# A change to a kernel

A Trainium2 kernel in raw Bass. Each change is traced through the code before it is run; then its result is given, and at the end why.

## The inputs

From the reference program:

~~~python
kernel_name = 'mk_flamingo_gated_d2_seqx_r8_74a391'
~~~

The reference program's inputs, by name, type and shape:

~~~text
x: float32 [8, 128, 128]
ctx_1024: float32 [8, 120, 128]
g_xattn: float32 [2]
g_ffn: float32 [2]
L0_xattn_ln_gamma: float32 [128]
L0_xattn_ln_beta: float32 [128]
L0_xattn_w_q: float32 [128, 1024]
L0_xattn_w_kv: float32 [128, 2048]
L0_xattn_w_out: float32 [1024, 128]
L0_xattn_b_out: float32 [128]
L0_xattn_gate: float32 [1]
L0_ffn_gate_w: float32 [128, 8]
L0_ffn_gate_b: float32 [8]
L0_ffn_w1: float32 [8, 128, 256]
L0_ffn_b1: float32 [8, 256]
L0_ffn_w2: float32 [8, 256, 128]
L0_ffn_b2: float32 [8, 128]
L1_xattn_Wq: float32 [128, 128]
L1_xattn_bq: float32 [128]
L1_xattn_Wk: float32 [128, 128]
L1_xattn_bk: float32 [128]
L1_xattn_Wv: float32 [128, 128]
L1_xattn_bv: float32 [128]
L1_ffn_Wr1: float32 [128, 32]
L1_ffn_br1: float32 [32]
L1_ffn_Wr2: float32 [32, 8]
L1_ffn_br2: float32 [8]
L1_ffn_Ws1: float32 [128, 512]
L1_ffn_bs1: float32 [512]
L1_ffn_Ws2: float32 [512, 128]
L1_ffn_bs2: float32 [128]
L1_ffn_We1: float32 [8, 128, 512]
L1_ffn_be1: float32 [8, 512]
L1_ffn_We2: float32 [8, 512, 128]
L1_ffn_be2: float32 [8, 128]
~~~

## The kernel

This version passes the check below. Parts that the changes do not touch are left out, as marked.

~~~python
import concourse.bass as bass
from concourse import mybir
from contextlib import ExitStack
F32 = mybir.dt.float32
F32R = mybir.dt.float32r
U32 = mybir.dt.uint32
ALU = mybir.AluOpType
ACT = mybir.ActivationFunctionType
AX = mybir.AxisListType.X
BANKS = 8
EPS = 1e-5
CUR=[None]; REC=[]
def _m(nc,dst,l,r,**k):
    REC.extend([CUR[0]]); return nc.tensor.matmul(dst,l,r,**k)
def _t(nc,*a,**k):
    REC.append(CUR[0]); return nc.tensor.transpose(*a,**k)
def flamingo_kernel(nc: bass.Bass, t, out: bass.AP):
    B, TOK, C = t["x"].shape
    SK = t["ctx_1024"].shape[1]
    INNER = t["L0_xattn_w_q"].shape[1]
    DH = 64
    H = INNER // DH
    CH = INNER // 128
    N = B * TOK
    HALF = N // 2
    HB = B // 2
    KHALF = HB * SK
    SCALE0 = float(DH) ** -0.5
    SCALE1 = float(C) ** -0.5
    E = t["L0_ffn_w1"].shape[0]
    HID0 = t["L0_ffn_w1"].shape[2]
    HC0 = HID0 // 128
    HID1 = t["L1_ffn_We1"].shape[2]
    HC1 = HID1 // 128
    R1 = t["L1_ffn_Wr1"].shape[1]
    HG = 4
    GROUPS = H // HG
    STEPS = B * GROUPS
    LT, LPV, LY = 3, 4, 7
    X0, X0N = "x", "x normed"
    schedule = []
    def expert_units(n, p):
        count = E if n == 1 else E + 1
        return [(n, p, (e if n == 1 else (e - 1) % count)) for e in range(count)]
    def route_items(n, p):
        return [("logits", n, p), ("top", n, p), ("weights", n, p), ("wT", n, p), ("b2", n, p)]
    def norm_items(n, p):
        return [("stats", n, p), ("xhat", n, p), ("xT", n, p)]
    units = expert_units(1, 0) + expert_units(1, 1) + expert_units(3, 0) + expert_units(3, 1)
    unit_at = {unit: u for u, unit in enumerate(units)}
    chunks_of = {1: HC0, 3: HC1}
    def add_units(mine, between):
        rest = list(between)
        def some():
            if rest:
                schedule.extend(rest.pop(0))
        for n, p, e in mine:
            u = unit_at[(n, p, e)]
            schedule.extend(("up", n, p, e, c) for c in range(chunks_of[n]))
            some()
            if u:
                schedule.append(("down", *units[u - 1]))
            some()
        return rest
    def one_by_one(items):
        return [[item] for item in items]
    schedule += [("ctxT", 0), ("split", "w_v", 0), ("split", "w_v", 1), ("ctxT", 1)]
    schedule += [("v0", 0, 0), ("v0", 0, 1), ("stats", X0, 0), ("v0", 1, 0), ("v0", 1, 1)]
    schedule += [("split", "w_k", 0), ("xhat", X0, 0), ("stats", X0, 1), ("v0", 2, 0), ("v0", 2, 1)]
    schedule += [("stats", X0N, 0), ("split", "w_k", 1), ("xhat", X0, 1), ("v0", 3, 0), ("v0", 3, 1)]
    schedule += [("cols",), ("xhat", X0N, 0), ("stats", X0N, 1), ("v0", 4, 0), ("v0", 4, 1)]
    schedule += [("split", "w_q", 0), ("xhat", X0N, 1), ("split", "w_q", 1)]
    schedule += [("v0", b, p) for b in range(5, B) for p in range(2)]
    for c in range(CH):
        schedule += [("k0", c, p) for p in range(2)]
        schedule += {3: [("xT", 0, 0)], 4: [("xT", 0, 1)], 5: [("xbias", 0)]}.get(c, [])
    for c in range(CH):
        schedule += [("q0", c, p) for p in range(2)]
        if c == CH - 2:
            schedule.append(("attend", 0))
    beside = norm_items(1, 0) + route_items(1, 0)
    first_done = HB * GROUPS - 1 + LY + 1
    tail = expert_units(1, 0)[:3]
    for i in range(1, STEPS + LY):
        schedule.append(("attend", i))
        if i in (6, 8, 10, 12):
            schedule.append(("split", "w1", (i - 6) // 2))
        if i >= first_done and beside:
            schedule.append(beside.pop(0))
        if i > STEPS and i % 2 == 0:
            add_units([tail.pop(0)], [])
    n_tail = 3 - len(tail)
    rest = add_units(expert_units(1, 0)[n_tail:], one_by_one(
        norm_items(1, 1) + route_items(1, 1) + [("k1", 0), ("v1", 0), ("k1", 1), ("v1", 1)]))
    attend1 = {p: norm_items(2, p) + [("q1", p), ("s1", p), ("pT1", p), ("o1", p)] for p in range(2)}
    into_ff1 = {p: norm_items(3, p) + [("xbias", 3, p), ("r1", p)] + route_items(3, p) for p in range(2)}
    splits = [("split", "we1", e) for e in [E, *range(E)]]
    chain = rest + [[], []] + one_by_one(attend1[0] + into_ff1[0])
    rest = add_units(expert_units(1, 1), [splits[k:k + 1] + items for k, items in enumerate(chain)])
    rest = add_units(expert_units(3, 0), rest + one_by_one(attend1[1] + into_ff1[1]))
    add_units(expert_units(3, 1), rest)
    schedule.append(("down", *units[-1]))
    def by_scalar(item):
        if item[0] == "v0":
            return item[2] == 1 or item[1] <= 4
        return item[2] == 1
    fill_at = {}
    fills_of_bank = [0] * BANKS
    def plan(key, bank):
        fill_at[key] = (bank, fills_of_bank[bank])
        fills_of_bank[bank] += 1
    FILLS = ("ctxT", "cols", "v0", "k0", "xT", "q0", "logits", "wT", "b2", "k1", "v1", "q1", "s1", "pT1", "o1",
             "r1", "up")
    turn = 0
    for item in schedule:
        if item[0] in FILLS:
            plan(item, turn % 6)
            turn += 1
        elif item[0] == "down":
            plan(item, 6 + unit_at[item[1:]] % 2)
        elif item[0] == "attend":
            i = item[1]
            if i < STEPS:
                plan(("s0", i), i % 2)
            if 0 <= i - LT < STEPS:
                plan(("pT0", i - LT), 2 + i % 2)
            if 0 <= i - LPV < STEPS and (i - LPV) % 2:
                plan(("o0", i - LPV), 4 + (i - LPV) // 2 % 2)
            if 0 <= i - LY < STEPS and (i - LY) % GROUPS == GROUPS - 1:
                plan(("y0", (i - LY) // GROUPS), 6 + (i - LY) // GROUPS % 2)
    with ExitStack() as ctx:
        def sb(name, shape, dt=F32):
            return ctx.enter_context(nc.sbuf_tensor(f"{name}_sb", shape, dt))
        def sem(name):
            return ctx.enter_context(nc.semaphore(name))
        bank = [ctx.enter_context(nc.psum_tensor(f"bank{i}", [128, 512], F32)) for i in range(BANKS)]
        bank_full = [sem(f"bank_full{i}") for i in range(BANKS)]
        bank_read = [sem(f"bank_read{i}") for i in range(BANKS)]
        def ps(key):
            return bank[fill_at[key][0]]
        def full(key):
            return bank_full[fill_at[key][0]]
        def read(key):
            return bank_read[fill_at[key][0]]
        def wait_full(eng, key):
            b, n = fill_at[key]
            eng.wait_ge(bank_full[b], n + 1)
        def wait_read(eng, key):
            b, n = fill_at[key]
            eng.wait_ge(bank_read[b], n + 1)
        def open_bank(eng, key):
            b, n = fill_at[key]
            if n:
                eng.wait_ge(bank_read[b], n)
            return bank[b]
        x = sb("x", [128, B, C])
        ctx_tok = sb("ctx_tok", [SK, B, C])
        ctxT = sb("ctxT", [C, B * SK])
        xnT_hi, xnT_lo = sb("xnT_hi", [C, N], F32R), sb("xnT_lo", [C, N], F32R)
        xhat = sb("xhat", [128, B, C])
        xnT = sb("xnT", [C, N])
        w_q = sb("w_q", [C, INNER])
        w_kv = sb("w_kv", [C, 2 * INNER])
        w_out = sb("w_out", [128, CH, C])
# ... lines 165 to 174 left out
        ROW_G = ROW_BS1 + HC1
        ROWS = ROW_G + 5
# ... lines 177 to 189 left out
        minus_half = sb("minus_half", [128, B])
        stats = sb("stats", [128, B, 6])
        mv = sb("mv", [128, B, 2])
        veps = sb("veps", [128, B])
        rstd = sb("rstd", [128, B])
        logits = sb("logits", [128, B, E])
        probs = sb("probs", [128, B, E])
        small = sb("small", [128, B])
        small2 = sb("small2", [128, B])
        psum1 = sb("psum1", [128, B])
        top = sb("top", [128, B, 8])
        top_at = sb("top_at", [128, B, 8], U32)
        top_atf = sb("top_atf", [128, B, 8])
# ... lines 203 to 206 left out
        with ExitStack() as turn1:
            def sb1(name, shape, dt=F32):
                return turn1.enter_context(nc.sbuf_tensor(f"{name}_sb", shape, dt))
            ctxT_hi, ctxT_lo = sb1("ctxT_hi", [C, B * SK], F32R), sb1("ctxT_lo", [C, B * SK], F32R)
        w1_hi = sb("w1_hi", [C, E, HID0], F32R)
        w1_lo = sb("w1_lo", [C, E, HID0], F32R)
        with ExitStack() as turn1:
            w_q_hi, w_q_lo = sb1("w_q_hi", [C, INNER], F32R), sb1("w_q_lo", [C, INNER], F32R)
        negmax = sb("negmax", [128, 2, HG])
# ... lines 216 to 218 left out
        pT0_own = sb("pT0_own", [SK, 2, HG, 128])
        with ExitStack() as turn1:
            w_v_hi, w_v_lo = sb1("w_v_hi", [C, INNER], F32R), sb1("w_v_lo", [C, INNER], F32R)
            w_k_hi, w_k_lo = sb1("w_k_hi", [C, INNER], F32R), sb1("w_k_lo", [C, INNER], F32R)
        with ExitStack() as turn1:
            qT = sb1("qT", [128, CH, N])
            kT = sb1("kT", [128, CH, B * SK])
# ... lines 226 to 231 left out
        v1 = sb("v1", [SK, B, C])
        p1 = sb("p1", [128, B, SK])
        pT1 = sb("pT1", [SK, B, 128])
# ... lines 235 to 239 left out
        parts = {
            "w_v": (w_kv[:, INNER:], w_v_hi[:], w_v_lo[:]),
            "w_k": (w_kv[:, 0:INNER], w_k_hi[:], w_k_lo[:]),
            "w_q": (w_q[:], w_q_hi[:], w_q_lo[:]),
            "w1": tuple(w[:].rearrange("p e h -> p (e h)") for w in (w1, w1_hi, w1_lo)),
            "we1": tuple(w[:].rearrange("p e h -> p (e h)") for w in (we1, we1_hi, we1_lo)),
        }
        loaded = {}
        for name in ("ctx", "x", "w_v", "w_k", "w_q", "w_out", "cols", "w1", "w2", "we1", "we2", "wqkv1",
                     "router", "rows", "gates"):
            loaded[name] = sem(f"loaded_{name}")
# ... lines 251 to 271 left out
        router_exp = sem("router_exp")
        weights_ready = sem("weights_ready")
        stored = sem("stored")
        def half_of(p):
            return slice(HB * p, HB * (p + 1))
        def bcast_rows(src, rows):
            return src.rearrange("(a n) -> a n", a=1).partition_broadcast(rows)
        block = ctx.enter_context(nc.Block())
        LOAD_COUNT = {"cols": 8, "rows": 5, "gates": 3, "router": 5, "wqkv1": 3, "we1": 2, "we2": 2}
        def wait_loaded(eng, name):
            eng.wait_ge(loaded[name], 16 * LOAD_COUNT.get(name, 1))
        row = lambda v: v.rearrange("(a n) -> a n", a=1)
        @block.sync
        def _(sp):
            def load(dst, src, name):
                sp.dma_start(dst, src).then_inc(loaded[name], 16)
            load(ctx_tok[:], t["ctx_1024"].rearrange("b s c -> s b c"), "ctx")
            load(x[:], t["x"].rearrange("b s c -> s b c"), "x")
            load(w_kv[:, INNER:], t["L0_xattn_w_kv"][:, INNER:], "w_v")
            load(w_kv[:, 0:INNER], t["L0_xattn_w_kv"][:, 0:INNER], "w_k")
            load(w_q[:], t["L0_xattn_w_q"], "w_q")
            sp.wait_ge(zeroed, 1)
            load(col_rows[ROW_B1:ROW_BE1, :], t["L0_ffn_b1"].rearrange("e (k p) -> (e k) p", p=128), "cols")
            load(col_rows[ROW_BE1:ROW_BS1, :], t["L1_ffn_be1"].rearrange("e (k p) -> (e k) p", p=128), "cols")
            load(col_rows[ROW_BS1:ROW_G, :], t["L1_ffn_bs1"].rearrange("(k p) -> k p", p=128), "cols")
            load(col_rows[GAMMA:GAMMA + 1, :], row(t["L0_xattn_ln_gamma"]), "cols")
            load(col_rows[BETA:BETA + 1, :], row(t["L0_xattn_ln_beta"]), "cols")
            load(col_rows[BQ:BQ + 1, :], row(t["L1_xattn_bq"]), "cols")
            load(col_rows[BK:BK + 1, :], row(t["L1_xattn_bk"]), "cols")
            load(col_rows[BR1:BR1 + 1, 0:R1], row(t["L1_ffn_br1"]), "cols")
            load(gates[:, 0:2], bcast_rows(t["g_xattn"], 128), "gates")
            load(gates[:, 2:4], bcast_rows(t["g_ffn"], 128), "gates")
            load(gates[:, 4:5], bcast_rows(t["L0_xattn_gate"], 128), "gates")
            load(w_out[:], t["L0_xattn_w_out"].rearrange("(k p) c -> p k c", p=128), "w_out")
            load(w1[:], t["L0_ffn_w1"].rearrange("e c h -> c e h"), "w1")
            load(w2[:], t["L0_ffn_w2"].rearrange("e (k p) c -> p e k c", p=128), "w2")
            load(we2[:, 0:E], t["L1_ffn_We2"].rearrange("e (k p) c -> p e k c", p=128), "we2")
            load(we2[:, E], t["L1_ffn_Ws2"].rearrange("(k p) c -> p k c", p=128), "we2")
            wait_full(sp, ("s0", STEPS - 1))
            wait_full(sp, ("o0", STEPS - 1))
            load(we1[:, 0:E, :], t["L1_ffn_We1"].rearrange("e c h -> c e h"), "we1")
            load(we1[:, E, :], t["L1_ffn_Ws1"], "we1")
            wait_read(sp, ("down", *expert_units(3, 0)[-1]))
            sp.dma_start(out[0:HB].rearrange("b s c -> s b c"), x[:, 0:HB, :]).then_inc(stored, 16)
            for i in range(HB):
                sp.wait_ge(x_ready, i + 1)
                sp.dma_start(out[HB + i], x[:, HB + i, :]).then_inc(stored, 16)
            sp.wait_ge(stored, 16 * (1 + HB))
        @block.gpsimd
        def _(pool):
            nc.gpsimd.memset(col_rows[:], 0.0).then_inc(zeroed, 1)
            nc.gpsimd.memset(ident[:], 0.0).then_inc(pool_chain, 1)
            pool.wait_ge(pool_chain, 1)
            nc.gpsimd.affine_select(out=ident[:], in_=ident[:], compare_op=ALU.not_equal, fill=1.0,
                                    base=0, pattern=[[-1, 128]], channel_multiplier=1).then_inc(ident_ready, 1)
            nc.gpsimd.memset(minus_half[:], -0.5).then_inc(consts_ready, 1)
            for e in range(E):
                nc.gpsimd.memset(iota_e[:, e:e + 1], float(e)).then_inc(consts_ready, 1)
            pool.wait_ge(consts_ready, E + 1)
            def load(dst, src, name):
                pool.dma_start(dst, src).then_inc(loaded[name], 16)
            late = [
                (b_out_row[:], bcast_rows(t["L0_xattn_b_out"], 128), "rows"),
                (bv_row[:], bcast_rows(t["L1_xattn_bv"], SK), "rows"),
                (bs2_row[:], bcast_rows(t["L1_ffn_bs2"], 128), "rows"),
                (gate_b_row[:], bcast_rows(t["L0_ffn_gate_b"], 128), "rows"),
                (br2_row[:], bcast_rows(t["L1_ffn_br2"], 128), "rows"),
                (gate_w[:], t["L0_ffn_gate_w"], "router"),
                (wr1[:], t["L1_ffn_Wr1"], "router"),
                (wr2[:], t["L1_ffn_Wr2"], "router"),
                (b2_0[:], t["L0_ffn_b2"], "router"),
                (b2_1[:], t["L1_ffn_be2"], "router"),
                (wqkv1[:, 0], t["L1_xattn_Wq"], "wqkv1"),
                (wqkv1[:, 1], t["L1_xattn_Wk"], "wqkv1"),
                (wqkv1[:, 2], t["L1_xattn_Wv"], "wqkv1"),
            ]
            norms = splits = 0
            for item in schedule:
                if item[0] == "split":
                    splits += 1
                    if item[1] != "w_v":
                        raw, hi, lo = parts[item[1]]
                        at = slice(512 * item[2], 512 * (item[2] + 1))
                        pool.wait_ge(hi_ready, splits)
                        nc.gpsimd.tensor_tensor(lo[:, at], raw[:, at], hi[:, at].bitcast(F32), ALU.subtract) \
                            .then_inc(lo_ready_pool, 1)
                elif item[0] == "attend" and 0 <= item[1] - 1 < STEPS:
                    j = item[1] - 1
                    pool.wait_ge(recip_ready, j + 1)
                    nc.gpsimd.tensor_tensor(p0[:, j % 4], p0[:, j % 4], recip0[:, j % 2, :].unsqueeze(2)
                                            .broadcast_to([128, HG, SK]), ALU.mult).then_inc(probs_ready, 1)
                elif item[0] == "stats":
                    p = item[2]
                    bs = slice(HB * p, HB * (p + 1))
                    norms += 1
                    pool.wait_ge(var_ready, norms)
                    nc.gpsimd.tensor_tensor(rstd[:, bs], veps[:, bs], minus_half[:, bs], ALU.pow) \
                        .then_inc(rstd_ready, 1)
                    if norms == 4:
                        for dst, src, name in late:
                            load(dst, src, name)
        @block.scalar
        def _(act):
            def copy_out(key, dst, src):
                wait_full(act, key)
                nc.scalar.copy(dst, src).then_inc(read(key), 1)
            shifted = 0
            gates_done = False
            for item in schedule:
                kind = item[0]
                if kind == "split":
                    name, i = item[1:]
                    raw, hi, lo = parts[name]
                    at = slice(512 * i, 512 * (i + 1))
                    wait_loaded(act, name)
                    nc.scalar.copy(hi[:, at], raw[:, at]).then_inc(hi_ready, 1)
                elif kind == "v0" and by_scalar(item):
                    _, b, p = item
                    copy_out(item, v0[:, b, H // 2 * p:H // 2 * (p + 1), 0:DH],
                             ps(item)[0:SK, :].rearrange("p (h d) -> p h d", d=DH))
                elif kind == "k0" and item[2] == 1:
                    if not gates_done:
                        gates_done = True
                        wait_loaded(act, "gates")
                        nc.scalar.activation(tanhs[:], gates[:], ACT.Tanh).then_inc(tanh_ready, 1)
                    copy_out(item, kT[:, item[1], KHALF:2 * KHALF], ps(item)[:, 0:KHALF])
                elif kind == "q0" and item[2] == 1:
                    copy_out(item, qT[:, item[1], HALF:N], ps(item)[:, :])
                elif kind == "attend":
                    i = item[1]
                    j = i - LT
                    if 0 <= j < STEPS:
                        if j >= 4:
                            wait_full(act, ("o0", (j - 4) | 1))
                        copy_out(("pT0", j), pT0[j % 4],
                                 ps(("pT0", j))[0:SK, :].rearrange("p (h q) -> p h q", h=HG))
                    j = i - LPV
                    if 0 <= j < STEPS and j % 2:
                        b, half = j // GROUPS, (j % GROUPS) // 2
                        if b >= 2:
# ... lines 412 to 414 left out
                    if i < STEPS:
                        wait_read(act, ("s0", i))
                        nc.scalar.activation(p0[:, i % 4], p0[:, i % 4], ACT.Exp, scale=SCALE0) \
                            .then_inc(exps0_ready, 1)
                elif kind == "logits":
                    bs = half_of(item[2])
                    shifted += 1
                    act.wait_ge(router_in, shifted)
                    nc.scalar.activation(probs[:, bs], logits[:, bs], ACT.Exp).then_inc(router_exp, 1)
                elif kind == "top" and item[1] == 3:
                    bs = half_of(item[2])
                    shifted += 1
                    act.wait_ge(router_in, shifted)
                    nc.scalar.activation(small[:, bs], small2[:, bs], ACT.Exp, scale=0.5).then_inc(router_exp, 1)
                elif kind == "s1":
                    wait_read(act, item)
                    for b in range(HB * item[1], HB * (item[1] + 1)):
                        nc.scalar.activation(p1[:, b, :], p1[:, b, :], ACT.Exp, scale=SCALE1,
                                             accum_out=psum1[:, b:b + 1]).then_inc(probs1_ready, 1)
                elif kind == "pT1":
                    copy_out(item, pT1[:, half_of(item[1]), :],
                             ps(item)[0:SK, :].rearrange("p (b q) -> p b q", q=128))
                elif kind == "r1":
                    p = item[1]
                    wait_full(act, item)
                    nc.scalar.activation(r1T[:, HALF * p:HALF * (p + 1)], ps(item)[0:R1, :], ACT.Relu,
                                         bias=cols[0:R1, BR1:BR1 + 1]).then_inc(read(item), 1)
                elif kind == "up":
                    _, n, p, e, c = item
                    u = unit_at[(n, p, e)]
                    if u >= 2:
                        wait_full(act, ("down", *units[u - 2]))
                    wait_full(act, item)
                    if n == 1:
                        col = ROW_B1 + e * HC0 + c
                    else:
                        col = (ROW_BE1 + e * HC1 if e < E else ROW_BS1) + c
                    nc.scalar.activation(hT[:, u % 2, c, :], ps(item)[:, :], ACT.Relu if n == 1 else ACT.Silu,
                                         bias=cols[:, col:col + 1]).then_inc(read(item), 1)
        @block.vector
        def _(dve):
            chain = [0]
            def link(ins):
                chain[0] += 1
                ins.then_inc(dve_chain, 1)
                dve.wait_ge(dve_chain, chain[0])
            def copy_out(key, dst, src):
                wait_full(dve, key)
                nc.vector.tensor_copy(dst, src).then_inc(read(key), 1)
            def split_two(raw, hi, lo, signal):
                link(nc.vector.tensor_copy(hi, raw))
                nc.vector.tensor_tensor(lo, raw, hi.bitcast(F32), ALU.subtract).then_inc(signal, 1)
            def attend(i):
                if i < STEPS:
                    key = ("s0", i)
                    s = ps(key)[:, 0:HG * SK].rearrange("p (h k) -> p h k", h=HG)
                    wait_full(dve, key)
                    link(nc.vector.tensor_reduce(negmax[:, i % 2, :], s, AX, ALU.max))
                    if i >= 4:
                        wait_full(dve, ("pT0", i - 4))
                    nc.vector.tensor_tensor(p0[:, i % 4], s, negmax[:, i % 2, :].unsqueeze(2)
                                            .broadcast_to([128, HG, SK]), ALU.subtract).then_inc(read(key), 1)
                j = i - 1
                if 0 <= j < STEPS:
                    dve.wait_ge(exps0_ready, j + 1)
                    link(nc.vector.tensor_reduce(sum0[:, j % 2, :], p0[:, j % 4], AX, ALU.add))
                    if j >= 2:
                        dve.wait_ge(probs_ready, j - 1)
                    nc.vector.reciprocal(recip0[:, j % 2, :], sum0[:, j % 2, :]).then_inc(recip_ready, 1)
                j = i - LY
                if 0 <= j < STEPS and j % GROUPS == GROUPS - 1:
                    b = j // GROUPS
                    key = ("y0", b)
                    wait_full(dve, key)
                    nc.vector.scalar_tensor_tensor(out=x[:, b, :], in0=ps(key)[:, 0:C], scalar=gA[:, 0:1],
                                                   in1=x[:, b, :], op0=ALU.mult, op1=ALU.add) \
                        .then_inc(read(key), 1)
                    wait_read(dve, key)
            norms = 0
            exps = 0
            probs1 = 0
            splits = 0
            for item in schedule:
                kind = item[0]
                if kind == "ctxT":
                    at = slice(KHALF * item[1], KHALF * (item[1] + 1))
                    copy_out(item, ctxT[:, at], ps(item)[:, 0:KHALF])
                    wait_read(dve, item)
                    split_two(ctxT[:, at], ctxT_hi[:, at], ctxT_lo[:, at], ctx_split)
                    if item[1] == 1:
                        wait_loaded(dve, "x")
                elif kind == "split":
                    splits += 1
                    if item[1] == "w_v":
                        raw, hi, lo = parts[item[1]]
                        at = slice(512 * item[2], 512 * (item[2] + 1))
                        dve.wait_ge(hi_ready, splits)
                        nc.vector.tensor_tensor(lo[:, at], raw[:, at], hi[:, at].bitcast(F32), ALU.subtract) \
                            .then_inc(lo_ready_dve, 1)
                elif kind == "cols":
                    copy_out(item, cols[:], ps(item)[:, 0:ROWS])
                elif kind == "v0" and not by_scalar(item):
                    _, b, p = item
                    copy_out(item, v0[:, b, H // 2 * p:H // 2 * (p + 1), 0:DH],
                             ps(item)[0:SK, :].rearrange("p (h d) -> p h d", d=DH))
                elif kind == "k0" and item[2] == 0:
                    copy_out(item, kT[:, item[1], 0:KHALF], ps(item)[:, 0:KHALF])
                elif kind == "q0" and item[2] == 0:
                    copy_out(item, qT[:, item[1], 0:HALF], ps(item)[:, :])
                elif kind == "stats":
                    _, n, p = item
                    src = xhat if n == X0N else x
                    bs = half_of(p)
                    for b in range(bs.start, bs.stop):
                        last = nc.vector.bn_stats(stats[:, b, :], src[:, b, :])
                    link(last)
                    for b in range(bs.start, bs.stop):
                        last = nc.vector.bn_aggr(mv[:, b, :], stats[:, b, :])
                    link(last)
                    nc.vector.tensor_scalar(veps[:, bs], mv[:, bs, 1], EPS, None, ALU.add).then_inc(var_ready, 1)
                elif kind == "xhat":
                    _, n, p = item
                    src = xhat if n == X0N else x
                    norms += 1
                    dve.wait_ge(rstd_ready, norms)
                    for b in range(HB * p, HB * (p + 1)):
                        last = nc.vector.tensor_scalar(xhat[:, b, :], src[:, b, :], mv[:, b, 0:1],
                                                       rstd[:, b:b + 1], ALU.subtract, ALU.mult)
                    if n == X0:
                        link(last)
                    else:
                        last.then_inc(xhat_ready, 1)
                elif kind == "xT":
                    _, n, p = item
                    dst = xnT[:, HALF * p:HALF * (p + 1)]
                    wait_full(dve, item)
                    if n == 0:
                        wait_read(dve, ("cols",))
                        nc.vector.tensor_scalar(dst, ps(item)[:, :], cols[:, GAMMA:GAMMA + 1],
                                                cols[:, BETA:BETA + 1], ALU.mult, ALU.add).then_inc(read(item), 1)
                    else:
                        nc.vector.tensor_copy(dst, ps(item)[:, :]).then_inc(read(item), 1)
                    if n in split_turn:
                        wait_read(dve, item)
                        at = slice(HALF * p, HALF * (p + 1))
                        split_two(dst, xnT_hi[:, at], xnT_lo[:, at], x_split)
                elif kind == "xbias":
                    if item[1] == 0:
                        dve.wait_ge(tanh_ready, 1)
                        link(nc.vector.tensor_tensor(gA[:], tanhs[:, 0:1], tanhs[:, 4:5], ALU.mult))
                        wait_loaded(dve, "rows")
                        bias, gate, bs = b_out_row, gA[:, 0:1], slice(0, B)
                    else:
                        bias, gate, bs = bs2_row, tanhs[:, 3:4], half_of(item[2])
                    link(nc.vector.scalar_tensor_tensor(
                        out=x[:, bs], in0=bias[:].unsqueeze(1).broadcast_to([128, bs.stop - bs.start, C]),
                        scalar=gate, in1=x[:, bs], op0=ALU.mult, op1=ALU.add))
                elif kind == "attend":
                    attend(item[1])
                elif kind == "logits":
                    _, n, p = item
                    bs = half_of(p)
                    lg = ps(item)[:, 0:HB * E].rearrange("p (b e) -> p b e", e=E)
                    bias = (gate_b_row if n == 1 else br2_row)[:].unsqueeze(1).broadcast_to([128, HB, E])
                    wait_full(dve, item)
                    nc.vector.tensor_tensor(logits[:, bs], lg, bias, ALU.add).then_inc(read(item), 1)
                    wait_read(dve, item)
                    link(nc.vector.tensor_reduce(small[:, bs], logits[:, bs], AX, ALU.max))
                    nc.vector.tensor_tensor(logits[:, bs], logits[:, bs],
                                            small[:, bs].unsqueeze(2).broadcast_to([128, HB, E]),
                                            ALU.subtract).then_inc(router_in, 1)
                elif kind == "top":
                    _, n, p = item
                    bs = half_of(p)
# ... lines 589 to 593 left out
                                                 small2[:, bs].unsqueeze(2).broadcast_to([128, HB, E]), ALU.mult))
                    for b in range(bs.start, bs.stop):
                        last = nc.vector.max(top[:, b, :], probs[:, b, :])
                    link(last)
                    for b in range(bs.start, bs.stop):
                        last = nc.vector.max_index(top_at[:, b, :], top[:, b, :], probs[:, b, :])
                    link(last)
                    if n == 3:
                        nc.vector.tensor_tensor(small2[:, bs], top[:, bs, 1], top[:, bs, 0], ALU.subtract) \
                            .then_inc(router_in, 1)
                elif kind == "weights":
                    _, n, p = item
                    bs = half_of(p)
                    link(nc.vector.tensor_copy(top_atf[:, bs], top_at[:, bs]))
                    for k in range(2):
                        last = nc.vector.tensor_tensor(
                            hot[:, k, bs], top_atf[:, bs, k:k + 1].broadcast_to([128, HB, E]),
                            iota_e[:].unsqueeze(1).broadcast_to([128, HB, E]), ALU.is_equal)
                    link(last)
                    if n == 3:
                        exps += 1
                        dve.wait_ge(router_exp, exps)
                        link(nc.vector.tensor_scalar(small2[:, bs], small[:, bs], 1.0, None, ALU.add))
                        link(nc.vector.reciprocal(topw[:, bs, 0], small2[:, bs]))
                        link(nc.vector.tensor_tensor(topw[:, bs, 1], topw[:, bs, 0], small[:, bs], ALU.mult))
                    tw = topw if n == 3 else top
                    for k in range(2):
                        last = nc.vector.tensor_tensor(hot[:, k, bs], hot[:, k, bs],
                                                       tw[:, bs, k:k + 1].broadcast_to([128, HB, E]), ALU.mult)
                    link(last)
                    link(nc.vector.tensor_tensor(wts[:, bs], hot[:, 0, bs], hot[:, 1, bs], ALU.add))
                    gate = tanhs[:, 2:3] if n == 1 else tanhs[:, 3:4]
                    nc.vector.tensor_scalar(wts[:, bs], wts[:, bs], gate, None, ALU.mult).then_inc(weights_ready, 1)
                elif kind == "wT":
                    p = item[2]
                    copy_out(item, wtsT[:, HALF * p:HALF * (p + 1)], ps(item)[0:E, :])
                elif kind == "b2":
                    xs = x[:, half_of(item[2]), :].rearrange("p b c -> p (b c)")
                    wait_full(dve, item)
                    nc.vector.tensor_tensor(xs, ps(item)[:, :], xs, ALU.add).then_inc(read(item), 1)
                    wait_read(dve, item)
                elif kind == "k1":
                    p = item[1]
                    wait_full(dve, item)
                    nc.vector.tensor_scalar(k1T[:, KHALF * p:KHALF * (p + 1)], ps(item)[:, 0:KHALF],
                                            cols[:, BK:BK + 1], None, ALU.add).then_inc(read(item), 1)
                elif kind == "v1":
                    wait_full(dve, item)
                    nc.vector.tensor_tensor(v1[:, half_of(item[1]), :],
                                            ps(item)[0:SK, :].rearrange("p (b c) -> p b c", c=C),
                                            bv_row[:].unsqueeze(1).broadcast_to([SK, HB, C]), ALU.add) \
                        .then_inc(read(item), 1)
                elif kind == "q1":
                    p = item[1]
                    wait_full(dve, item)
                    nc.vector.tensor_scalar(q1T[:, HALF * p:HALF * (p + 1)], ps(item)[:, :],
                                            cols[:, BQ:BQ + 1], None, ALU.add).then_inc(read(item), 1)
                elif kind == "s1":
                    bs = half_of(item[1])
                    s = ps(item)[:, 0:KHALF].rearrange("p (b k) -> p b k", b=HB)
                    wait_full(dve, item)
                    link(nc.vector.tensor_reduce(small[:, bs], s, AX, ALU.max))
                    nc.vector.tensor_tensor(p1[:, bs, :], s, small[:, bs].unsqueeze(2)
                                            .broadcast_to([128, HB, SK]), ALU.subtract).then_inc(read(item), 1)
                elif kind == "o1":
                    bs = half_of(item[1])
                    probs1 += HB
# ... lines 661 to 663 left out
                    wait_full(dve, item)
                    for i, b in enumerate(range(bs.start, bs.stop)):
                        last = nc.vector.scalar_tensor_tensor(out=x[:, b, :], in0=ps(item)[:, C * i:C * (i + 1)],
                                                              scalar=small[:, b:b + 1], in1=x[:, b, :],
                                                              op0=ALU.mult, op1=ALU.add)
                    last.then_inc(read(item), 1)
                    wait_read(dve, item)
                elif kind == "down":
                    _, n, p, e = item
                    final = item[1:] == units[-1]
                    wait_full(dve, item)
                    for i, b in enumerate(range(HB * p, HB * (p + 1))):
                        w = wts[:, b, e:e + 1] if e < E else tanhs[:, 3:4]
                        last = nc.vector.scalar_tensor_tensor(out=x[:, b, :], in0=ps(item)[:, C * i:C * (i + 1)],
                                                              scalar=w, in1=x[:, b, :], op0=ALU.mult, op1=ALU.add)
# ... lines 679 to 684 left out
        def _(pe):
            def attend(i):
                if i < STEPS:
# ... lines 688 to 691 left out
                    for j in range(HG):
# ... lines 693 to 698 left out
                        last = _m(nc, dst[:, SK * j:SK * (j + 1)], qT[r0:r0 + DH, c, 128 * b:128 * (b + 1)],
                                                kT[r0:r0 + DH, c, SK * b:SK * (b + 1)], start=True, stop=True)
                    last.then_inc(full(key), 1)
                m = i - LT
# ... lines 703 to 709 left out
                m = i - LPV
                if 0 <= m < STEPS and m % 2:
                    key = ("o0", m); CUR[0]=key
                    b, half = m // GROUPS, (m % GROUPS) // 2
# ... lines 714 to 719 left out
                    for j in range(HG):
                        for odd in range(2):
                            last = _m(nc, dst[DH * odd:DH * (odd + 1), 128 * j:128 * (j + 1)],
                                                    v0[:, b, 2 * (half * HG + j) + odd, :],
                                                    pT0[(m - 1 + odd) % 4][:, j, :], start=True, stop=True)
                    last.then_inc(full(key), 1)
                m = i - LY
                if 0 <= m < STEPS and m % GROUPS == GROUPS - 1:
                    b = m // GROUPS
                    key = ("y0", b); CUR[0]=key
# ... lines 730 to 739 left out
            def first(name):
                if name not in seen:
                    seen.add(name)
                    wait_loaded(pe, name)
            def product(dst, lhsT, rhs, cols_l, cols_r):
                (lh, ll), (rh, rl) = lhsT, rhs
                _m(nc, dst, lh[:, cols_l], rl[:, cols_r], start=True, stop=False)
                _m(nc, dst, lh[:, cols_l], rh[:, cols_r], start=False, stop=False)
                return _m(nc, dst, ll[:, cols_l], rh[:, cols_r], start=False, stop=True)
# ... lines 749 to 753 left out
            for item in schedule:
# ... lines 755 to 803 left out
                elif kind == "logits":
                    _, n, p = item
                    first("router")
                    wait_read(pe, ("xT", n, p) if n == 1 else ("r1", p))
                    src, w = (xnT, gate_w) if n == 1 else (r1T, wr2)
                    for i in range(HB):
# ... lines 810 to 812 left out
                elif kind == "wT":
                    p = item[2]
                    weight_sets += 1
                    pe.wait_ge(weights_ready, weight_sets)
                    for i in range(HB):
                        last = _t(nc, dst[0:E, 128 * i:128 * (i + 1)], wts[:, HB * p + i, :], ident[:])
                elif kind == "b2":
                    _, n, p = item
                    wait_read(pe, ("wT", n, p))
                    for i in range(HB):
                        b = HB * p + i
# ... lines 824 to 836 left out
                elif kind == "q1":
                    p = item[1]
                    wait_read(pe, ("xT", 2, p))
                    last = _m(nc, dst[:, :], wqkv1[:, 0, :], xnT[:, HALF * p:HALF * (p + 1)],
                                            start=True, stop=True)
                elif kind == "s1":
                    p = item[1]
                    wait_read(pe, ("q1", p))
                    wait_read(pe, ("k1", p))
                    for i in range(HB):
                        b = HB * p + i
# ... lines 848 to 855 left out
                elif kind == "o1":
                    p = item[1]
                    wait_read(pe, ("pT1", p))
                    wait_read(pe, ("v1", p))
                    for i in range(HB):
                        b = HB * p + i
                        last = _m(nc, dst[:, C * i:C * (i + 1)], pT1[:, b, :], v1[:, b, :],
                                                start=True, stop=True)
                elif kind == "r1":
                    p = item[1]
                    first("router")
                    wait_read(pe, ("xT", 3, p))
                    last = _m(nc, dst[0:R1, :], wr1[:], xnT[:, HALF * p:HALF * (p + 1)],
                                            start=True, stop=True)
# ... lines 870 to 893 left out
_OUT = ((8, 128, 128), "float32")
def kernel(**inputs):
# ... lines 896 to 901 left out
    for name, value in inputs.items():
        a = _np.ascontiguousarray(value)
        arrays[f"in_{name}"] = a
        tensors[name] = nc.dram_tensor(f"in_{name}", a.shape, _mybir.dt.from_np(a.dtype),
                                       kind="ExternalInput").ap()
    out = nc.dram_tensor("out_0", _OUT[0], _mybir.dt.from_np(_np.dtype(_OUT[1])), kind="ExternalOutput").ap()
# ... lines 908 to 911 left out
~~~

## The check

Each version is built for the chip and then run in the instruction-level simulator with its race detector on. The run must end, and the outputs must be finite and agree with the reference within bounds. A version can fail by a data race, a semaphore race, a deadlock, NaN or inf, wrong values, a read of memory that it has not written, or a refusal by the build. The simulator fills memory that was never written with NaN and refuses most reads of bytes that still belong to an earlier tile.

## Change 1, to the kernel above

~~~diff
--- before.py
+++ after.py
@@ -36,6 +36,7 @@
     HG = 4
     GROUPS = H // HG
     STEPS = B * GROUPS
+    G2, G3 = ("xhat",), ("xhat", "weights")
     LT, LPV, LY = 3, 4, 7
     X0, X0N = "x", "x normed"
     schedule = []
@@ -73,36 +74,43 @@
     schedule += [("v0", b, p) for b in range(5, B) for p in range(2)]
     for c in range(CH):
         schedule += [("k0", c, p) for p in range(2)]
-        schedule += {3: [("xT", 0, 0)], 4: [("xT", 0, 1)], 5: [("xbias", 0)]}.get(c, [])
+        schedule += {3: [("xT", 0, 0)], 4: [("xT", 0, 1)]}.get(c, [])
     for c in range(CH):
         schedule += [("q0", c, p) for p in range(2)]
         if c == CH - 2:
             schedule.append(("attend", 0))
-    beside = norm_items(1, 0) + route_items(1, 0)
+    spaced = {k: item for k, item in zip((0, 1, 3, 5, 6, 8, 10, 11), norm_items(1, 0) + route_items(1, 0))}
     first_done = HB * GROUPS - 1 + LY + 1
     tail = expert_units(1, 0)[:3]
     for i in range(1, STEPS + LY):
         schedule.append(("attend", i))
+        if i == 2:
+            schedule.append(("xbias", 0))
         if i in (6, 8, 10, 12):
             schedule.append(("split", "w1", (i - 6) // 2))
-        if i >= first_done and beside:
-            schedule.append(beside.pop(0))
+        if i - first_done in spaced:
+            schedule.append(spaced[i - first_done])
         if i > STEPS and i % 2 == 0:
             add_units([tail.pop(0)], [])
     n_tail = 3 - len(tail)
+    def with_gaps(items, after):
+        return [part for item in items for part in ([[item], []] if item[0] in after else [[item]])]
     rest = add_units(expert_units(1, 0)[n_tail:], one_by_one(
-        norm_items(1, 1) + route_items(1, 1) + [("k1", 0), ("v1", 0), ("k1", 1), ("v1", 1)]))
-    attend1 = {p: norm_items(2, p) + [("q1", p), ("s1", p), ("pT1", p), ("o1", p)] for p in range(2)}
-    into_ff1 = {p: norm_items(3, p) + [("xbias", 3, p), ("r1", p)] + route_items(3, p) for p in range(2)}
+        [("stats", 1, 1), ("xhat", 1, 1), ("k1", 0), ("xT", 1, 1), ("logits", 1, 1), ("top", 1, 1), ("v1", 0),
+         ("weights", 1, 1), ("k1", 1), ("v1", 1), ("wT", 1, 1), ("b2", 1, 1)]))
+    attend1 = {p: with_gaps(norm_items(2, p) + [("q1", p), ("s1", p), ("pT1", p), ("o1", p)], G2) for p in range(2)}
+    into_ff1 = {p: with_gaps(norm_items(3, p) + [("xbias", 3, p), ("r1", p)] + route_items(3, p), G3)
+                for p in range(2)}
     splits = [("split", "we1", e) for e in [E, *range(E)]]
-    chain = rest + [[], []] + one_by_one(attend1[0] + into_ff1[0])
+    chain = rest + [[], []] + attend1[0] + into_ff1[0]
     rest = add_units(expert_units(1, 1), [splits[k:k + 1] + items for k, items in enumerate(chain)])
-    rest = add_units(expert_units(3, 0), rest + one_by_one(attend1[1] + into_ff1[1]))
+    rest = add_units(expert_units(3, 0), rest + attend1[1] + into_ff1[1])
     add_units(expert_units(3, 1), rest)
     schedule.append(("down", *units[-1]))
+    import sys as _s; print(" ".join("".join(map(str,x))+("\n" if x[0]=="down" else "") for x in schedule))
     def by_scalar(item):
         if item[0] == "v0":
-            return item[2] == 1 or item[1] <= 4
+            return True
         return item[2] == 1
     fill_at = {}
     fills_of_bank = [0] * BANKS
@@ -355,11 +363,16 @@
                         pool.wait_ge(hi_ready, splits)
                         nc.gpsimd.tensor_tensor(lo[:, at], raw[:, at], hi[:, at].bitcast(F32), ALU.subtract) \
                             .then_inc(lo_ready_pool, 1)
+                    if item == ("split", "w_q", 1):
+                        for load_args in late[:5]:
+                            load(*load_args)
                 elif item[0] == "attend" and 0 <= item[1] - 1 < STEPS:
                     j = item[1] - 1
                     pool.wait_ge(recip_ready, j + 1)
                     nc.gpsimd.tensor_tensor(p0[:, j % 4], p0[:, j % 4], recip0[:, j % 2, :].unsqueeze(2)
                                             .broadcast_to([128, HG, SK]), ALU.mult).then_inc(probs_ready, 1)
+                    if 8 <= j < len(late) + 3:
+                        load(*late[j - 3])
                 elif item[0] == "stats":
                     p = item[2]
                     bs = slice(HB * p, HB * (p + 1))
@@ -367,9 +380,6 @@
                     pool.wait_ge(var_ready, norms)
                     nc.gpsimd.tensor_tensor(rstd[:, bs], veps[:, bs], minus_half[:, bs], ALU.pow) \
                         .then_inc(rstd_ready, 1)
-                    if norms == 4:
-                        for dst, src, name in late:
-                            load(dst, src, name)
         @block.scalar
         def _(act):
             def copy_out(key, dst, src):
@@ -494,6 +504,7 @@
             exps = 0
             probs1 = 0
             splits = 0
+            weight_sets = 0
             for item in schedule:
                 kind = item[0]
                 if kind == "ctxT":
@@ -624,6 +635,8 @@
                     link(nc.vector.tensor_tensor(wts[:, bs], hot[:, 0, bs], hot[:, 1, bs], ALU.add))
                     gate = tanhs[:, 2:3] if n == 1 else tanhs[:, 3:4]
                     nc.vector.tensor_scalar(wts[:, bs], wts[:, bs], gate, None, ALU.mult).then_inc(weights_ready, 1)
+                    weight_sets += 1
+                    dve.wait_ge(weights_ready, weight_sets)
                 elif kind == "wT":
                     p = item[2]
                     copy_out(item, wtsT[:, HALF * p:HALF * (p + 1)], ps(item)[0:E, :])
~~~

### Trace

1. The diff, hunk by hunk.
 - `G2, G3`: names of items after which an empty slot is put.
 - Schedule: `("xbias", 0)` moves from k0 c=5 to after attend 2. `spaced` replaces `beside`. The (1,1) list is reordered with k1/v1 inside it. `with_gaps` lengthens `attend1` and `into_ff1`. A `print` is added. All `v0` copies go to the scalar engine.
 - Pool: the `late` loads move to after `("split","w_q",1)` (five "rows") and to attends j = 8 and up (one each).
 - Vector: a wait on `weights_ready` after each `weights`.

2. Sizes. Two 512-wide splits of w_q give INNER=1024, H=16, GROUPS=4. With B=8, STEPS=32. Four 512-wide splits of w1 give E*HID0=2048. The splits `[E, *range(E)]` of we1 give HID1=512, HC1=4. `nc.vector.max` into 8 columns of `probs[128,B,E]` suggests E of at least 8. With E=16, we1 with hi and lo take 102 KiB, we2 34, w1 with hi and lo 24, w2 8, x, xhat and the xnT tiles 20, w_q/w_kv/w_out 16 and v0 32, which is 236 KiB against the 224 KiB active per partition that the Trainium skill's SBUF page states. So E=8, HID0=256.

3. Late loads. `len(late)` is 13. `8 <= j < 16` gives indices 5 to 12, so with `late[:5]` each entry is loaded once, and "router" gets 5 and "wqkv1" gets 3 as `LOAD_COUNT` asks. Can a reader come first? The vector engine waits for "rows" in `xbias 0` at attend 2, before logits and v1 read their rows. The tensor engine has `first("router")` in logits at i=28, after j=15. Pool reaches these loads without needing those readers. Closed.

4. `xbias 0` at attend 2. It writes `gA` and x. The first y0 reads `gA` at i=LY+3=10, and `link` waits lie between. `tanh_ready` is raised during k0, earlier in the scalar order. The x sum commutes with y0. Closed by `link`.

5. `v0` all on scalar. Each fill still gets one increment through `copy_out`, and `open_bank` waits for n reads before the next fill. One reader replaces another under the same semaphore, so no count changes. The vector waits lost there guarded only the vector copies: the qT tile over the w_v/w_k bytes is written after `wait_full` on q0, later in tensor order than v0 and k0. The PSUM page of the Trainium skill says matmuls complete in program order. That holds.

6. `spaced`: first_done=16-1+7+1=23. Items fall at i=23, 24, 26, 28, 29, 31, 33, 34, and the loop ends at i=38, so none is lost. y0 for b=3 is at i=22, before stats(1,0). At i=34 b2(1,0) precedes the first tail unit, whose ups need xT(1,0) from i=26. Down of unit 0 comes at i=36, after weights at i=31. Good.

7. `weights_ready` wait: one increment per `weights`, and `weight_sets` rises by one each time, so the wait is met by its own instruction. It covers downs that read `wts` before wT. Harmless.

8. Now the slots of `add_units`: `some()` is called twice per unit, after the ups and after the down. The unit groups have 8, 8, 9, 9 units, three of the first already used. So slots are 10, 16, 18, 18.
 - (1,0): 12 entries, 10 consumed; wT(1,1) and b2(1,1) remain. xT(1,1) is entry 3, before up(1,1). Fine.
 - (1,1): chain = 2 + 2 empty + `attend1[0]` + `into_ff1[0]`. `attend1` is 7 items and one gap after xhat = 8. `into_ff1` is 10 items and gaps after xhat and weights = 12. Total 24. Positions: 4 stats2, 5 xhat, 6 empty, 7 xT, 8 q1, 9 s1, 10 pT1, 11 o1, 12 stats3, 13 xhat, 14 empty, 15 xT(3,0). Sixteen are consumed, so xT(3,0) takes the very last slot. It lands before the first up(3,0). Eight remain: xbias, r1, logits, top, weights, empty, wT, b2.

9. Is weights(3,0) early enough for down(3,0,0)? The first unit of that group is the shared one, e=8, which uses `tanhs`. Unit 18 is third; its first slot, position 4, holds weights(3,0), and then comes `("down", *units[17])`, e=0. In time. Step 7's wait covers the read.

10. The (3,0) group: 18 slots, entries 8 + 8 + 12 = 28. Positions 0 to 7 are the remainder; 8 stats2(1), 9 xhat, 10 empty, 11 xT, 12 q1, 13 s1, 14 pT1, 15 o1, 16 stats3(1), 17 xhat(3,1). The slots are now used up. What remains is empty, xT(3,1), xbias, r1 and so on.

11. What does `add_units(expert_units(3, 1), rest)` emit? For its first unit, `schedule.extend(("up", 3, 1, 8, c) ...)` for c=0..3 comes first, then `some()` pops the empty entry, then the down of unit 24, then `some()` pops xT(3,1). So all four ups of (3,1,8) stand before `("xT", 3, 1)` in the one schedule that the tensor, vector, scalar and Pool engines walk. Before the change the corresponding list was 5 + 7 + 10 = 22 entries with xT(3,1) at position 14 of 18, so it came in time. The three gaps ahead of it in `attend1` and `into_ff1` for each half, counted through, pushed it out: it is the 46th entry against 44 slots.

12. Consequence. up(3,1) needs the normalized half 1 in `xnT_hi`/`xnT_lo`, which the vector engine writes in `split_two` under `("xT", 3, 1)` after `wait_full(dve, item)`. That fill is made by the tensor engine's xT(3,1) transposes, which come later in tensor order than the ups. The tensor engine's `up` lines are left out, so its wait is not quoted. A guard on that input, whether `wait_read` on the xT key or the `x_split` count, would be met only by a vector instruction that waits on a transpose behind the blocked up. With such a guard the tensor engine cannot proceed, and the scalar and vector engines then block in `wait_full`. Were there no guard for this half, the ups would read the xT(2,1)-era or older splits and give finite wrong values.

13. Weighing. Loads, banks, weights and the moved xbias close. The misplaced xT(3,1) is certain on every schedule. The passing order makes up depend on a cross-engine write of xnT splits with `x_split` as its signal, so a wait is expected, and the forecast is a hang of the tensor engine at the first up of (3,1), with wrong values as the weaker alternative.

Verdict before the run: it deadlocks (chance of passing: 4 in 100).

### Result

The version deadlocked.

~~~text
DeadlockException: Deadlock detected!
simulate(): machine quiescent with 10 timeline(s) still parked — deadlock:
  Core 0: PE waits for DVE, DVE waits for PE.
  Core 0: PE is stuck at I-3812 (EventSemaphore, just before kernel.py:14): x_split (Sem148) is 5 and must be >= 6. DVE I-1804 (TensorTensor, kernel.py:476) would add 1, but comes 7 instructions after I-1794, where DVE is stuck.
  Core 0: DVE is stuck at I-1794 (TensorScalarPtr, kernel.py:690): bank_full6 (Sem106) is 16 and must be >= 17. PE I-3854 (Matmult, kernel.py:14) would add 1, but comes 33 instructions after I-3812, where PE is stuck; 4 more instructions would add to it.
  Core 0: ACT is stuck at I-770 (Activation, kernel.py:462): bank_full4 (Sem104) is 32 and must be >= 33. PE I-3815 (Matmult, kernel.py:14) would add 1, but comes 3 instructions after I-3812, where PE is stuck; 6 more instructions would add to it.
  Core 0: PL is stuck at I-4277 (EventSemaphore, just after kernel.py:381): barrier_Pool_Activation_PE_DVE_SP_gather (Sem96) is 0 and must be >= 4. ACT I-4268 (Drain, just after kernel.py:462) would add 1, but comes 77 instructions after I-770, where ACT is stuck; 3 more instructi
~~~

## Trying a fix

Step 11 found it. PE stops at the first up of (3,1) with `x_split` 5 of 6; DVE stops earlier at unit 24's down, `bank_full6` 16 of 17, before the split at I-1804. Two chain entries must go; the older empty pair preserves every new gap.

~~~diff
--- before.py
+++ after.py
@@ -103,5 +103,5 @@
                 for p in range(2)}
     splits = [("split", "we1", e) for e in [E, *range(E)]]
-    chain = rest + [[], []] + attend1[0] + into_ff1[0]
+    chain = rest + attend1[0] + into_ff1[0]
     rest = add_units(expert_units(1, 1), [splits[k:k + 1] + items for k, items in enumerate(chain)])
     rest = add_units(expert_units(3, 0), rest + attend1[1] + into_ff1[1])
~~~

The chain has 22 entries, so 6 remain after 16 slots. In (3,0), xT(3,1) then takes position 17, the last of 18, before the ups. stats(2,0) moves to position 2, after the last down of (1,0); weights(3,1) stays at position 4, before its first use. All nine we1 splits still fit. The margin is zero, and omitted waits or a hidden race in the earlier placements remain the risk. Chance of passing: 90 in 100.

The patched version passed the check.

The run confirms the patched order in the simulator; the patched version was not run on a chip. It cures the fault and gives up two older empty slots. "Two chain entries must go" is too strong: sharing slots or dropping two new gaps is another place to mend. "weights(3,1) stays at position 4" is false: it stood at 6, after `("down", 3, 1, 0)`, its first use. The patch mends that too; no run tested it alone.

## Why change 1 failed

A wait cannot be met by an instruction queued behind what it blocks. The message shows that cycle: PE waits for `x_split`, the split that would raise it stands behind DVE's wait for unit 24's down, and the matmuls of that down stand behind PE's wait. Before the change, `("xT", 3, 1)` was the 41st entry of 44 slots, and that margin protected the order; after it, it was the 46th. The change was not run on a chip, but the chip's streams and semaphores would stop likewise; the Trainium skill's hang page lists unsatisfiable waits as a cause.

The trace in hindsight. The trace's forecast was right. Steps 10 and 11 decided it.

Step 11 is false in "The three gaps ahead of it in `attend1` and `into_ff1` for each half". Half 0 has three, but half 1 has two ahead of xT(3,1), five in all, which is exactly 46 − 41.

Step 2's total of 236 KiB rests on left-out allocations and assumes that no tiles share bytes. Its result E=8 is confirmed by `bank_full6`: the 17th fill is unit 24's down and 4 more follow, for units 26 to 32, so the 4E + 2 units number 34.

Step 12 guessed the guard from left-out lines. The message settles it as a wait on `x_split`, so the wrong-values alternative falls.

Step 9 tested weights against its first down for half 0 only. The same test for half 1 would have shown a second misplacement that the deadlock hid: in the failing version weights(3,1) fell at position 6 of the last group, while `("down", 3, 1, 0)` comes just after position 4. The patched version puts it at 4.

To carry over. When entries, empty ones included, are added to work that is interleaved into a fixed number of slots, recount where each producer lands against its first consumer, in the same group or the next, including what a group emits before its first slot.
